# A change to a kernel

A Trainium2 kernel in raw Bass. Each change is traced through the code before it is run; then its result is given, and at the end why.

## The reference

~~~python
import numpy as np
import jax
import jax.numpy as jnp
def _softmax(x, axis=-1):
    return jax.nn.softmax(x, axis=axis)
def _gelu(x):
    return jax.nn.gelu(x, approximate=True)
def _silu(x):
    return jax.nn.silu(x)
def _sigmoid(x):
    return jax.nn.sigmoid(x)
def _layernorm(x, axis=-1, eps=1e-05):
    m = jnp.mean(x, axis=axis, keepdims=True)
    v = jnp.var(x, axis=axis, keepdims=True)
    return (x - m) / jnp.sqrt(v + eps)
def _scatter_add(tgt, idx, src, axis=0):
    return tgt.at[idx].add(src)
def _segment_sum(src, seg, n):
    return jax.ops.segment_sum(src, seg, n)
kernel_name = 'mk_rec_standalone_d1_rec_r8_4c93f6'
def setup_inputs(seed: int=0):
    np.random.seed(seed)
    _w = jnp.asarray
    def _rec_inputs():
        import jax
        import jax.numpy as jnp
        _rk = jax.random.key(seed)
        r_x = jax.random.bernoulli(jax.random.fold_in(_rk, 1), 0.0009984, (1024, 10202)).astype(jnp.float32)
        return r_x
    r_x = _rec_inputs()
    def _L0_rec_setup():
        import jax, jax.numpy as jnp
        import numpy as np
        VOCAB = 10202
        DIM = 32
        BATCH = 512
        key = jax.random.key(seed)
        k1, k2 = jax.random.split(key)
        x = (jax.random.uniform(k1, (BATCH, VOCAB), dtype=jnp.float32) < 0.001).astype(jnp.float32)
        w = jax.random.normal(k2, (VOCAB, DIM), dtype=jnp.float32) * 0.05
        b = jnp.zeros((DIM,), dtype=jnp.float32)
        return {'x': x, 'w': w, 'b': b}
    _L0_rec_all = _L0_rec_setup()
    _L0_rec_in = {k: v for k, v in _L0_rec_all.items() if k in ('w', 'b')}
    del _L0_rec_all
    return {'r_x': r_x, 'L0_rec_w': _L0_rec_in['w'], 'L0_rec_b': _L0_rec_in['b']}
def reference(r_x, L0_rec_w, L0_rec_b):
    import jax
    import jax.numpy as jnp
    def _L0_rec_ref(x, w, b):
        import jax, jax.numpy as jnp
        import numpy as np
        VOCAB = 10202
        DIM = 32
        BATCH = 512
        h = jax.nn.sigmoid(x @ w + b)
        y_pred = jax.nn.sigmoid(h @ w.T)
        return y_pred
    y = _L0_rec_ref(r_x, L0_rec_w, L0_rec_b)
    return y
_drawn_inputs = setup_inputs
def setup_inputs(seed=0):
    import zlib
    import numpy as np
    out = dict(_drawn_inputs(seed))
    spreads = {'L0_rec_b': (0.0, 2.0)}
    factors = {'r_x': 8.0}
    for name, (base, spread) in spreads.items():
        noise = np.random.default_rng([zlib.crc32(name.encode()), seed]).standard_normal(out[name].shape)
        drawn = base * np.exp(spread * noise) if base else spread * noise
        out[name] = jnp.asarray(drawn.astype(out[name].dtype))
    for name, factor in factors.items():
        out[name] = (out[name] * factor).astype(out[name].dtype)
    return out
~~~

## The kernel

This version passes the check below.

~~~python
import concourse.bass as bass
from concourse import mybir
from contextlib import ExitStack
def rec_autoencoder(nc: bass.Bass, x: bass.AP, w: bass.AP, b: bass.AP, y: bass.AP):
    f32 = mybir.dt.float32
    f32r = mybir.dt.float32r
    ALU = mybir.AluOpType
    ACT = mybir.ActivationFunctionType
    ROWS, V = x.shape
    D = w.shape[1]
    P = 128
    GROUPS = P // D
    TILES = ROWS // P
    BLOCKS = -(-V // P)
    LAST = V - (BLOCKS - 1) * P
    ROUND = 4
    ROUNDS = BLOCKS // ROUND
    CHUNK_ROUNDS = 4
    CHUNK = CHUNK_ROUNDS * ROUND * P
    CHUNKS = ROUNDS // CHUNK_ROUNDS
    BANK = 512
    PAIR = 2 * BANK
    PAIRS = -(-V // PAIR)
    BEHIND = 3
    LAG = 2
    SPLIT_AT = 4
    H_COPIES = 2
    TURNED = 4
    FILLS = BLOCKS // ROUND
    FILL_FROM = 6
    assert V > (PAIRS - 1) * PAIR and BLOCKS % (ROUND * CHUNK_ROUNDS) == 0 and ROUNDS == 2 * PAIRS
    x_tiles = x.rearrange("(t p) v -> t p v", p=P)
    y_tiles = y.rearrange("(t p) v -> t p v", p=P)
    def chunk_cols(c):
        return slice(c * CHUNK, min(V, (c + 1) * CHUNK))
    def pair_cols(k):
        return slice(k * PAIR, min(V, (k + 1) * PAIR))
    ctx = ExitStack()
    with ctx:
        def sb(name, shape, dt=f32):
            return ctx.enter_context(nc.sbuf_tensor(name, shape, dt))
        def pb(name, shape):
            return ctx.enter_context(nc.psum_tensor(name, shape, f32))
        def sem(name):
            return ctx.enter_context(nc.semaphore(name))
        x_sb = sb("x_sb", [P, 2 * CHUNKS, CHUNK])
        y_sb = sb("y_sb", [P, CHUNKS, CHUNK])
        w_sb = sb("w_sb", [P, BLOCKS, D])
        w_stack = sb("w_stack", [P, BLOCKS * P], f32r)
        turned = sb("turned", [P, TURNED, ROUND * P])
        quarters = sb("quarters", [P, P])
        h_sb = sb("h_sb", [P, 2, P])
        h_stack = sb("h_stack", [P, 2, P], f32r)
        bias = sb("bias", [P, 1])
        warm = sb("warm", [1, 1])
        ident = sb("ident", [P, P])
        same_d = sb("same_d", [P, P])
        parts = y_sb[:, :, :].rearrange("p a b -> p (a b)").rearrange("p (c g d) -> p c g d", g=GROUPS, d=D)
        turn_ps = [pb(f"turn_ps{i}", [P, BANK]) for i in range(2)]
        sum_ps = [pb(f"sum_ps{i}", [P, BANK]) for i in range(2)]
        logit_ps = [pb(f"logit_ps{i}", [P, PAIR]) for i in range(2)]
        w_loaded = sem("w_loaded")
        w_padded = sem("w_padded")
        bias_loaded = sem("bias_loaded")
        consts_ready = sem("consts_ready")
        pool_step = sem("pool_step")
        part_rounded = sem("part_rounded")
        part_left = sem("part_left")
        parts_copied = sem("parts_copied")
        w_turned = sem("w_turned")
        w_stacked_dve = sem("w_stacked_dve")
        w_stacked_act = sem("w_stacked_act")
        x_loaded = [sem(f"x_loaded{i}") for i in range(2 * CHUNKS)]
        round_turned = sem("round_turned")
        round_copied = sem("round_copied")
        round_summed = sem("round_summed")
        quarters_copied = sem("quarters_copied")
        sum_ready = sem("sum_ready")
        h_ready = sem("h_ready")
        h_split = sem("h_split")
        logits_ready = sem("logits_ready")
        probs_ready = sem("probs_ready")
        stored = [sem(f"stored{i}") for i in range(CHUNKS)]
        def fill_bank(f):
            return logit_ps[f // 2 % 2][:, f % 2 * BANK:(f % 2 + 1) * BANK]
        def fill_stack(f):
            return w_stack[:, f * BANK:(f + 1) * BANK]
        def fills_after(t, r):
            at = ROUNDS * t + r - FILL_FROM - 1
            return [at, at + 1] if at % 2 == 0 and 0 <= at < FILLS else []
        block = ctx.enter_context(nc.Block())
        @block.sync
        def _(sp):
            def load(t, parity, c):
                cols = chunk_cols(c)
                slot = parity * CHUNKS + c
                sp.dma_start(x_sb[:, slot, 0:cols.stop - cols.start],
                             x_tiles[t, :, cols]).then_inc(x_loaded[slot], 16)
            def store(t, k):
                if k % 2:
                    cols = chunk_cols(k // 2)
                    sp.wait_ge(probs_ready, PAIRS * t + k + 1)
                    sp.dma_start(y_tiles[t, :, cols],
                                 y_sb[:, k // 2, 0:cols.stop - cols.start]).then_inc(stored[k // 2], 16)
            def tile_step(t, parity, loads, stores, late_stores):
                for r in range(ROUNDS):
                    if loads and r % CHUNK_ROUNDS == CHUNK_ROUNDS - 1:
                        sp.wait_ge(round_turned, ROUNDS * t + r + 1)
                        load(t + 2, parity, r // CHUNK_ROUNDS)
                    if r % 2:
                        k = r // 2
                        if k < BEHIND and late_stores:
                            store(t - 2, PAIRS - BEHIND + k)
                        if k >= BEHIND and stores:
                            store(t - 1, k - BEHIND)
            for t in range(2):
                for c in range(CHUNKS):
                    load(t, t, c)
            tile_step(0, 0, True, False, False)
            tile_step(1, 1, True, True, False)
            with sp.Fori(0, (TILES - 4) // 2) as i:
                for e in range(2):
                    tile_step(2 * i + 2 + e, e, True, True, True)
            for t in range(TILES - 2, TILES):
                tile_step(t, t % 2, False, True, True)
            for k in range(BEHIND):
                store(TILES - 2, PAIRS - BEHIND + k)
            for k in range(PAIRS):
                store(TILES - 1, k)
            for c in range(CHUNKS):
                sp.wait_ge(stored[c], 16 * TILES)
        @block.gpsimd
        def _(pool):
            steps = [0]
            def step(ins):
                steps[0] += 1
                ins.then_inc(pool_step, 1)
                pool.wait_ge(pool_step, steps[0])
            nc.gpsimd.memset(w_sb[:, BLOCKS - 1, :], 0.0).then_inc(w_padded, 1)
            step(nc.gpsimd.memset(ident[:, :], 0.0))
            step(nc.gpsimd.affine_select(out=ident[:, :], in_=ident[:, :], compare_op=ALU.not_equal, fill=1.0,
                                         base=0, pattern=[[-1, P]], channel_multiplier=1))
            step(nc.gpsimd.memset(same_d[:, :], 0.0))
            for g in range(GROUPS):
                v = same_d[:, :].rearrange("p (g d) -> p g d", d=D)
                ins = nc.gpsimd.affine_select(out=v, in_=v, compare_op=ALU.not_equal, fill=1.0,
                                              base=-g * D, pattern=[[0, GROUPS], [-1, D]], channel_multiplier=1)
                if g < GROUPS - 1:
                    step(ins)
            ins.then_inc(consts_ready, 1)
        @block.scalar
        def _(act):
            def decode(t, k, first):
                cols = pair_cols(k)
                n = cols.stop - cols.start
                act.wait_ge(logits_ready, PAIRS * t + k + 1)
                if not first and k % 2 == 0:
                    act.wait_ge(stored[k // 2], 16 * t)
                at = k % 2 * PAIR
                nc.scalar.activation(y_sb[:, k // 2, at:at + n], logit_ps[k % 2][:, 0:n],
                                     ACT.Sigmoid).then_inc(probs_ready, 1)
            def encode(t, parity):
                act.wait_ge(sum_ready, t + 1)
                for out in (h_sb, h_stack):
                    nc.scalar.activation(out[:, parity, :], sum_ps[parity][:, 0:P], ACT.Sigmoid,
                                         bias=bias[:, 0:1]).then_inc(h_ready, 1)
            def fill(f):
                act.wait_ge(w_turned, f + 1)
                nc.scalar.copy(fill_stack(f), fill_bank(f)).then_inc(w_stacked_act, 1)
            def tile_step(t, parity):
                for k in range(PAIRS):
                    if k == 1:
                        encode(t - 1, parity)
                    if k < BEHIND:
                        decode(t - 2, PAIRS - BEHIND + k, False)
                    else:
                        decode(t - 1, k - BEHIND, False)
            act.dma_start(w_sb[:, 0:BLOCKS - 1, :],
                          w[0:(BLOCKS - 1) * P, :].rearrange("(c p) d -> p c d", p=P)).then_inc(w_loaded, 16)
            act.wait_ge(w_padded, 1)
            act.dma_start(w_sb[0:LAST, BLOCKS - 1, :], w[(BLOCKS - 1) * P:V, :]).then_inc(w_loaded, 16)
            for g in range(GROUPS):
                act.dma_start(bias[g * D:(g + 1) * D, 0:1], b.rearrange("(d o) -> d o", o=1)).then_inc(bias_loaded, 16)
            act.wait_ge(consts_ready, 1)
            nc.scalar.activation(warm[0:1, 0:1], ident[0:1, 0:1], ACT.Sigmoid)
            act.wait_ge(part_rounded, 1)
            nc.scalar.copy(parts[:, :, 2, :], parts[:, :, 0, :]).then_inc(parts_copied, 1)
            act.wait_ge(part_left, 1)
            nc.scalar.copy(parts[:, :, 3, :], parts[:, :, 1, :]).then_inc(parts_copied, 1)
            for r in range(ROUNDS):
                for f in fills_after(0, r)[1:]:
                    fill(f)
            for k in range(PAIRS):
                if k == 1:
                    act.wait_ge(bias_loaded, 16 * GROUPS)
                    encode(0, 0)
                for f in fills_after(1, 2 * k + 1)[1:]:
                    fill(f)
                if k >= BEHIND:
                    decode(0, k - BEHIND, True)
            for k in range(PAIRS):
                if k == 1:
                    encode(1, 1)
                if k < BEHIND:
                    decode(0, PAIRS - BEHIND + k, True)
                else:
                    decode(1, k - BEHIND, False)
            with act.Fori(0, (TILES - 4) // 2) as i:
                for e in range(2):
                    tile_step(2 * i + 3 + e, e)
            tile_step(TILES - 1, TILES % 2)
            decode(TILES - 2, PAIRS - BEHIND, False)
            encode(TILES - 1, (TILES - 1) % 2)
            for k in range(PAIRS - BEHIND + 1, PAIRS):
                decode(TILES - 2, k, False)
            for k in range(PAIRS):
                decode(TILES - 1, k, False)
        @block.vector
        def _(dve):
            def copy_round(t, r, first):
                slot = r % TURNED
                dve.wait_ge(round_turned, ROUNDS * t + r + 1)
                if not (first and r < TURNED):
                    dve.wait_ge(round_summed, ROUNDS * t + r + 1 - TURNED)
                if r < ROUNDS - 1:
                    nc.vector.tensor_copy(turned[:, slot, :], turn_ps[r % 2][:, :]).then_inc(round_copied, 1)
                else:
                    full = (ROUND - 1) * P
                    nc.vector.tensor_copy(turned[:, slot, 0:full], turn_ps[r % 2][:, 0:full])
                    nc.vector.tensor_copy(turned[0:LAST, slot, full:],
                                          turn_ps[r % 2][0:LAST, full:]).then_inc(round_copied, 1)
            def copy_quarters(t, parity, first):
                dve.wait_ge(round_summed, ROUNDS * (t + 1))
                if not first:
                    dve.wait_ge(sum_ready, t)
                nc.vector.tensor_copy(quarters[:, :], sum_ps[parity][:, 0:P]).then_inc(quarters_copied, 1)
            def split_h(t, parity):
                dve.wait_ge(h_ready, H_COPIES * (t + 1))
                low = h_stack[2 * D:4 * D, parity, :]
                nc.vector.tensor_tensor(low, h_sb[2 * D:4 * D, parity, :], low.bitcast(f32),
                                        ALU.subtract).then_inc(h_split, 1)
            def tile_step(t, parity, first):
                for r in range(ROUNDS):
                    copy_round(t, r, False)
                    if r == LAG - 1:
                        copy_quarters(t - 1, 1 - parity, first)
                    if r == SPLIT_AT:
                        split_h(t - 1, 1 - parity)
            def fill(f):
                dve.wait_ge(w_turned, f + 1)
                nc.vector.tensor_copy(fill_stack(f), fill_bank(f)).then_inc(w_stacked_dve, 1)
            for r in range(ROUNDS):
                copy_round(0, r, True)
                if r == LAG - 1:
                    dve.wait_ge(w_loaded, 32)
                    nc.vector.tensor_copy(parts[:, :, 0, :].bitcast(f32r), w_sb[:, :, :]).then_inc(part_rounded, 1)
                    dve.wait_ge(part_rounded, 1)
                    nc.vector.tensor_tensor(parts[:, :, 1, :], w_sb[:, :, :], parts[:, :, 0, :],
                                            ALU.subtract).then_inc(part_left, 1)
                for f in fills_after(0, r)[0:1]:
                    fill(f)
            for r in range(ROUNDS):
                copy_round(1, r, False)
                if r == LAG - 1:
                    copy_quarters(0, 0, True)
                if r == SPLIT_AT:
                    split_h(0, 0)
                for f in fills_after(1, r)[0:1]:
                    fill(f)
            with dve.Fori(0, (TILES - 2) // 2) as i:
                for e in range(2):
                    tile_step(2 * i + 2 + e, e, False)
            copy_quarters(TILES - 1, (TILES - 1) % 2, False)
            split_h(TILES - 1, (TILES - 1) % 2)
        @block.tensor
        def _(pe):
            def turn(t, parity, r):
                bank = turn_ps[r % 2]
                slot = parity * CHUNKS + r // CHUNK_ROUNDS
                for j in range(ROUND):
                    at = (r % CHUNK_ROUNDS * ROUND + j) * P
                    n = P if (r, j) != (ROUNDS - 1, ROUND - 1) else LAST
                    ins = nc.tensor.transpose(bank[0:n, j * P:(j + 1) * P], x_sb[:, slot, at:at + n], ident[:, :])
                ins.then_inc(round_turned, 1)
            def add_round(parity, r):
                for j in range(ROUND):
                    n = P if (r, j) != (ROUNDS - 1, ROUND - 1) else LAST
                    ins = nc.tensor.matmul(sum_ps[parity][j * D:(j + 1) * D, 0:P], w_sb[0:n, ROUND * r + j, :],
                                           turned[0:n, r % TURNED, j * P:(j + 1) * P],
                                           start=(r == 0), stop=(r == ROUNDS - 1))
                ins.then_inc(round_summed, 1)
            def add_quarters(t, parity):
                pe.wait_ge(quarters_copied, t + 1)
                nc.tensor.matmul(sum_ps[parity][:, 0:P], same_d[:, :], quarters[:, :],
                                 start=True, stop=True).then_inc(sum_ready, 1)
            def decode(t, parity, k, free):
                if k == 0:
                    pe.wait_ge(h_split, t + 1)
                if free:
                    pe.wait_ge(probs_ready, PAIRS * t + k - 1)
                cols = pair_cols(k)
                for at in range(cols.start, cols.stop, BANK):
                    n = min(BANK, cols.stop - at)
                    out = logit_ps[k % 2][:, at - cols.start:at - cols.start + n]
                    ins = nc.tensor.matmul(out, h_stack[:, parity, :], w_stack[:, at:at + n], start=True, stop=True)
                ins.then_inc(logits_ready, 1)
            def fill(f):
                if f == 0:
                    pe.wait_ge(part_left, 1)
                    pe.wait_ge(parts_copied, 2)
                if f >= 4:
                    pe.wait_ge(w_stacked_act if f % 2 else w_stacked_dve, f // 2 - 1)
                for j in range(ROUND):
                    lhs = parts[:, f * ROUND + j, :, :].rearrange("p g d -> p (g d)")
                    ins = nc.tensor.transpose(fill_bank(f)[:, j * P:(j + 1) * P], lhs, ident[:, :])
                ins.then_inc(w_turned, 1)
            def round_step(t, parity, use, r, started, reuse):
                if r % CHUNK_ROUNDS == 0:
                    pe.wait_ge(x_loaded[parity * CHUNKS + r // CHUNK_ROUNDS], 16 * use)
                if started or r >= LAG:
                    pe.wait_ge(round_copied, ROUNDS * t + r + 1 - LAG)
                turn(t, parity, r)
                if r >= LAG:
                    if r == LAG and reuse:
                        pe.wait_ge(h_ready, H_COPIES * (t - 1))
                    add_round(parity, r - LAG)
                elif started:
                    add_round(1 - parity, ROUNDS - LAG + r)
                if r == LAG + 1 and started:
                    add_quarters(t - 1, 1 - parity)
            pe.wait_ge(consts_ready, 1)
            for r in range(ROUNDS):
                if r == LAG:
                    pe.wait_ge(w_loaded, 32)
                round_step(0, 0, 1, r, False, False)
                for f in fills_after(0, r):
                    fill(f)
            for r in range(ROUNDS):
                round_step(1, 1, 1, r, True, False)
                for f in fills_after(1, r):
                    fill(f)
                if r % 2 and r // 2 >= BEHIND:
                    if r // 2 == BEHIND:
                        pe.wait_ge(w_stacked_dve, FILLS // 2)
                        pe.wait_ge(w_stacked_act, FILLS // 2)
                    decode(0, 0, r // 2 - BEHIND, r // 2 - BEHIND >= 2)
            with pe.Fori(0, (TILES - 2) // 2) as i:
                for e in range(2):
                    t = 2 * i + 2 + e
                    for r in range(ROUNDS):
                        round_step(t, e, i + 2, r, True, True)
                        if r % 2 and r // 2 < BEHIND:
                            decode(t - 2, e, PAIRS - BEHIND + r // 2, True)
                        if r % 2 and r // 2 >= BEHIND:
                            decode(t - 1, 1 - e, r // 2 - BEHIND, True)
            last = (TILES - 1) % 2
            pe.wait_ge(round_copied, ROUNDS * TILES)
            for r in range(ROUNDS - LAG, ROUNDS):
                add_round(last, r)
            decode(TILES - 2, 1 - last, PAIRS - BEHIND, True)
            add_quarters(TILES - 1, last)
            for k in range(PAIRS - BEHIND + 1, PAIRS):
                decode(TILES - 2, 1 - last, k, True)
            for k in range(PAIRS):
                decode(TILES - 1, last, k, True)
_INS = ['r_x', 'L0_rec_w', 'L0_rec_b']
def kernel(**inputs):
    import numpy as _np
    import concourse.bacc as _bacc
    from concourse import mybir as _mybir
    from concourse.bass_utils import run_bass_kernel_spmd as _run
    nc = _bacc.Bacc("TRN2", target_bir_lowering=False, num_devices=1)
    arrays, args = {}, []
    for name in _INS:
        a = _np.ascontiguousarray(inputs[name])
        arrays[f"in_{name}_dram"] = a
        args.append(nc.dram_tensor(f"in_{name}_dram", a.shape, _mybir.dt.from_np(a.dtype), kind="ExternalInput").ap())
    shape = inputs['r_x'].shape
    args.append(nc.dram_tensor("out_0_dram", shape, _mybir.dt.float32, kind="ExternalOutput").ap())
    rec_autoencoder(nc, *args)
    r = _run(nc, [arrays], core_ids=[0])
    return r.results[0]["out_0_dram"]
~~~

## The check

Each version is built for the chip and then run in the instruction-level simulator with its race detector on. The run must end, and the outputs must be finite and agree with the reference within bounds. A version can fail by a data race, a semaphore race, a deadlock, NaN or inf, wrong values, a read of memory that it has not written, or a refusal by the build. The simulator fills memory that was never written with NaN and refuses most reads of bytes that still belong to an earlier tile.

## Change 1, to the kernel above

~~~diff
--- before.py
+++ after.py
@@ -27,7 +27,12 @@
     H_COPIES = 2
     TURNED = 4
     FILLS = BLOCKS // ROUND
-    FILL_FROM = 6
+    PER_PART = BLOCKS
+    BACK = BANK // D
+    BACKS = BLOCKS // BACK
+    HALVES = 2
+    FULL = V // PER_PART
+    REST = V - FULL * PER_PART
     assert V > (PAIRS - 1) * PAIR and BLOCKS % (ROUND * CHUNK_ROUNDS) == 0 and ROUNDS == 2 * PAIRS
     x_tiles = x.rearrange("(t p) v -> t p v", p=P)
     y_tiles = y.rearrange("(t p) v -> t p v", p=P)
@@ -51,6 +56,7 @@
         quarters = sb("quarters", [P, P])
         h_sb = sb("h_sb", [P, 2, P])
         h_stack = sb("h_stack", [P, 2, P], f32r)
+        add_parts = sb("add_parts", [P, D], f32r)
         bias = sb("bias", [P, 1])
         warm = sb("warm", [1, 1])
         ident = sb("ident", [P, P])
@@ -64,12 +70,13 @@
         bias_loaded = sem("bias_loaded")
         consts_ready = sem("consts_ready")
         pool_step = sem("pool_step")
+        add_parts_ready = sem("add_parts_ready")
         part_rounded = sem("part_rounded")
         part_left = sem("part_left")
         parts_copied = sem("parts_copied")
         w_turned = sem("w_turned")
-        w_stacked_dve = sem("w_stacked_dve")
-        w_stacked_act = sem("w_stacked_act")
+        w_copied_dve = sem("w_copied_dve")
+        w_copied_act = sem("w_copied_act")
         x_loaded = [sem(f"x_loaded{i}") for i in range(2 * CHUNKS)]
         round_turned = sem("round_turned")
         round_copied = sem("round_copied")
@@ -81,13 +88,18 @@
         logits_ready = sem("logits_ready")
         probs_ready = sem("probs_ready")
         stored = [sem(f"stored{i}") for i in range(CHUNKS)]
-        def fill_bank(f):
+        w_loads = [(0, 96), (96, 112), (112, FULL)]
+        W_LOADS = len(w_loads) + 1
+        def half(i):
+            return slice(i * BLOCKS // HALVES, (i + 1) * BLOCKS // HALVES)
+        def w_bank(f):
             return logit_ps[f // 2 % 2][:, f % 2 * BANK:(f % 2 + 1) * BANK]
-        def fill_stack(f):
-            return w_stack[:, f * BANK:(f + 1) * BANK]
-        def fills_after(t, r):
-            at = ROUNDS * t + r - FILL_FROM - 1
-            return [at, at + 1] if at % 2 == 0 and 0 <= at < FILLS else []
+        def w_place(f):
+            if f < FILLS:
+                return w_stack[:, :].rearrange("k (p c) -> k c p", c=PER_PART)[:, f * ROUND:(f + 1) * ROUND, :]
+            return w_sb[:, (f - FILLS) * BACK:(f - FILLS + 1) * BACK, :]
+        def w_bank_as_placed(f):
+            return w_bank(f).rearrange("k (c p) -> k c p", c=ROUND if f < FILLS else BACK)
         block = ctx.enter_context(nc.Block())
         @block.sync
         def _(sp):
@@ -113,6 +125,14 @@
                             store(t - 2, PAIRS - BEHIND + k)
                         if k >= BEHIND and stores:
                             store(t - 1, k - BEHIND)
+            for n, (p0, p1) in enumerate(w_loads):
+                if n == 1:
+                    sp.wait_ge(w_padded, 1)
+                sp.dma_start(w_sb[p0:p1, :, :],
+                             w[p0 * PER_PART:p1 * PER_PART, :].rearrange("(p c) d -> p c d", c=PER_PART)
+                             ).then_inc(w_loaded, 16)
+            sp.dma_start(w_sb[FULL:FULL + 1, 0:REST, :],
+                         w[FULL * PER_PART:V, :].rearrange("(p c) d -> p c d", p=1)).then_inc(w_loaded, 16)
             for t in range(2):
                 for c in range(CHUNKS):
                     load(t, t, c)
@@ -136,7 +156,7 @@
                 steps[0] += 1
                 ins.then_inc(pool_step, 1)
                 pool.wait_ge(pool_step, steps[0])
-            nc.gpsimd.memset(w_sb[:, BLOCKS - 1, :], 0.0).then_inc(w_padded, 1)
+            nc.gpsimd.memset(w_sb[P - D:P, REST:PER_PART, :], 0.0).then_inc(w_padded, 1)
             step(nc.gpsimd.memset(ident[:, :], 0.0))
             step(nc.gpsimd.affine_select(out=ident[:, :], in_=ident[:, :], compare_op=ALU.not_equal, fill=1.0,
                                          base=0, pattern=[[-1, P]], channel_multiplier=1))
@@ -164,9 +184,6 @@
                 for out in (h_sb, h_stack):
                     nc.scalar.activation(out[:, parity, :], sum_ps[parity][:, 0:P], ACT.Sigmoid,
                                          bias=bias[:, 0:1]).then_inc(h_ready, 1)
-            def fill(f):
-                act.wait_ge(w_turned, f + 1)
-                nc.scalar.copy(fill_stack(f), fill_bank(f)).then_inc(w_stacked_act, 1)
             def tile_step(t, parity):
                 for k in range(PAIRS):
                     if k == 1:
@@ -175,27 +192,22 @@
                         decode(t - 2, PAIRS - BEHIND + k, False)
                     else:
                         decode(t - 1, k - BEHIND, False)
-            act.dma_start(w_sb[:, 0:BLOCKS - 1, :],
-                          w[0:(BLOCKS - 1) * P, :].rearrange("(c p) d -> p c d", p=P)).then_inc(w_loaded, 16)
-            act.wait_ge(w_padded, 1)
-            act.dma_start(w_sb[0:LAST, BLOCKS - 1, :], w[(BLOCKS - 1) * P:V, :]).then_inc(w_loaded, 16)
             for g in range(GROUPS):
                 act.dma_start(bias[g * D:(g + 1) * D, 0:1], b.rearrange("(d o) -> d o", o=1)).then_inc(bias_loaded, 16)
             act.wait_ge(consts_ready, 1)
             nc.scalar.activation(warm[0:1, 0:1], ident[0:1, 0:1], ACT.Sigmoid)
-            act.wait_ge(part_rounded, 1)
-            nc.scalar.copy(parts[:, :, 2, :], parts[:, :, 0, :]).then_inc(parts_copied, 1)
-            act.wait_ge(part_left, 1)
-            nc.scalar.copy(parts[:, :, 3, :], parts[:, :, 1, :]).then_inc(parts_copied, 1)
-            for r in range(ROUNDS):
-                for f in fills_after(0, r)[1:]:
-                    fill(f)
+            for i in range(HALVES):
+                act.wait_ge(part_rounded, i + 1)
+                nc.scalar.copy(parts[:, half(i), 2, :], parts[:, half(i), 0, :]).then_inc(parts_copied, 1)
+                act.wait_ge(part_left, i + 1)
+                nc.scalar.copy(parts[:, half(i), 3, :], parts[:, half(i), 1, :]).then_inc(parts_copied, 1)
+            for f in range(1, FILLS + BACKS, 2):
+                act.wait_ge(w_turned, f + 1)
+                nc.scalar.copy(w_place(f), w_bank_as_placed(f)).then_inc(w_copied_act, 1)
             for k in range(PAIRS):
                 if k == 1:
                     act.wait_ge(bias_loaded, 16 * GROUPS)
                     encode(0, 0)
-                for f in fills_after(1, 2 * k + 1)[1:]:
-                    fill(f)
                 if k >= BEHIND:
                     decode(0, k - BEHIND, True)
             for k in range(PAIRS):
@@ -246,27 +258,28 @@
                         copy_quarters(t - 1, 1 - parity, first)
                     if r == SPLIT_AT:
                         split_h(t - 1, 1 - parity)
-            def fill(f):
-                dve.wait_ge(w_turned, f + 1)
-                nc.vector.tensor_copy(fill_stack(f), fill_bank(f)).then_inc(w_stacked_dve, 1)
+            dve.wait_ge(consts_ready, 1)
+            nc.vector.tensor_copy(add_parts[0:2 * D, :], same_d[0:2 * D, 0:D])
+            nc.vector.memset(add_parts[2 * D:P, :], 0.0).then_inc(add_parts_ready, 1)
+            dve.wait_ge(w_loaded, 16 * W_LOADS)
+            for i in range(HALVES):
+                high = parts[:, half(i), 0, :]
+                nc.vector.tensor_copy(high.bitcast(f32r), w_sb[:, half(i), :]).then_inc(part_rounded, 1)
+                dve.wait_ge(part_rounded, i + 1)
+                nc.vector.tensor_tensor(parts[:, half(i), 1, :], w_sb[:, half(i), :], high,
+                                        ALU.subtract).then_inc(part_left, 1)
             for r in range(ROUNDS):
+                if r == LAG:
+                    for f in range(0, FILLS + BACKS, 2):
+                        dve.wait_ge(w_turned, f + 1)
+                        nc.vector.tensor_copy(w_place(f), w_bank_as_placed(f)).then_inc(w_copied_dve, 1)
                 copy_round(0, r, True)
-                if r == LAG - 1:
-                    dve.wait_ge(w_loaded, 32)
-                    nc.vector.tensor_copy(parts[:, :, 0, :].bitcast(f32r), w_sb[:, :, :]).then_inc(part_rounded, 1)
-                    dve.wait_ge(part_rounded, 1)
-                    nc.vector.tensor_tensor(parts[:, :, 1, :], w_sb[:, :, :], parts[:, :, 0, :],
-                                            ALU.subtract).then_inc(part_left, 1)
-                for f in fills_after(0, r)[0:1]:
-                    fill(f)
             for r in range(ROUNDS):
                 copy_round(1, r, False)
                 if r == LAG - 1:
                     copy_quarters(0, 0, True)
                 if r == SPLIT_AT:
                     split_h(0, 0)
-                for f in fills_after(1, r)[0:1]:
-                    fill(f)
             with dve.Fori(0, (TILES - 2) // 2) as i:
                 for e in range(2):
                     tile_step(2 * i + 2 + e, e, False)
@@ -304,16 +317,28 @@
                     out = logit_ps[k % 2][:, at - cols.start:at - cols.start + n]
                     ins = nc.tensor.matmul(out, h_stack[:, parity, :], w_stack[:, at:at + n], start=True, stop=True)
                 ins.then_inc(logits_ready, 1)
-            def fill(f):
-                if f == 0:
-                    pe.wait_ge(part_left, 1)
-                    pe.wait_ge(parts_copied, 2)
-                if f >= 4:
-                    pe.wait_ge(w_stacked_act if f % 2 else w_stacked_dve, f // 2 - 1)
-                for j in range(ROUND):
-                    lhs = parts[:, f * ROUND + j, :, :].rearrange("p g d -> p (g d)")
-                    ins = nc.tensor.transpose(fill_bank(f)[:, j * P:(j + 1) * P], lhs, ident[:, :])
-                ins.then_inc(w_turned, 1)
+            def turn_w():
+                for f in range(FILLS + BACKS):
+                    if f * HALVES % FILLS == 0 and f < FILLS:
+                        done = f * HALVES // FILLS + 1
+                        pe.wait_ge(part_left, done)
+                        pe.wait_ge(parts_copied, 2 * done)
+                    if f == FILLS:
+                        pe.wait_ge(add_parts_ready, 1)
+                        pe.wait_ge(w_copied_dve, FILLS // 2)
+                        pe.wait_ge(w_copied_act, FILLS // 2)
+                    elif f >= 4:
+                        pe.wait_ge(w_copied_act if f % 2 else w_copied_dve, f // 2 - 1)
+                    if f < FILLS:
+                        for j in range(ROUND):
+                            lhs = parts[:, f * ROUND + j, :, :].rearrange("p g d -> p (g d)")
+                            ins = nc.tensor.transpose(w_bank(f)[:, j * P:(j + 1) * P], lhs, ident[:, :])
+                    else:
+                        for j in range(BACK):
+                            at = ((f - FILLS) * BACK + j) * P
+                            ins = nc.tensor.matmul(w_bank(f)[:, j * D:(j + 1) * D], w_stack[:, at:at + P],
+                                                   add_parts[:, :], start=True, stop=True)
+                    ins.then_inc(w_turned, 1)
             def round_step(t, parity, use, r, started, reuse):
                 if r % CHUNK_ROUNDS == 0:
                     pe.wait_ge(x_loaded[parity * CHUNKS + r // CHUNK_ROUNDS], 16 * use)
@@ -331,18 +356,13 @@
             pe.wait_ge(consts_ready, 1)
             for r in range(ROUNDS):
                 if r == LAG:
-                    pe.wait_ge(w_loaded, 32)
+                    turn_w()
+                    pe.wait_ge(w_copied_dve, (FILLS + BACKS + 1) // 2)
+                    pe.wait_ge(w_copied_act, (FILLS + BACKS) // 2)
                 round_step(0, 0, 1, r, False, False)
-                for f in fills_after(0, r):
-                    fill(f)
             for r in range(ROUNDS):
                 round_step(1, 1, 1, r, True, False)
-                for f in fills_after(1, r):
-                    fill(f)
                 if r % 2 and r // 2 >= BEHIND:
-                    if r // 2 == BEHIND:
-                        pe.wait_ge(w_stacked_dve, FILLS // 2)
-                        pe.wait_ge(w_stacked_act, FILLS // 2)
                     decode(0, 0, r // 2 - BEHIND, r // 2 - BEHIND >= 2)
             with pe.Fori(0, (TILES - 2) // 2) as i:
                 for e in range(2):
~~~

### Trace

1. Hunks, in order.
 - Constants: PER_PART=80, BACK=16, BACKS=5, HALVES=2, FULL=127, REST=42. V=10202, BLOCKS=80, LAST=90, ROUNDS=FILLS=20.
 - New `add_parts` [128,32] f32r and `add_parts_ready`; `w_stacked_*` become `w_copied_*`; helpers `half`, `w_bank`, `w_place`, `w_bank_as_placed`.
 - SP: four loads of `w_sb` in layout row = p*80+c, on `w_loaded`.
 - Pool: the memset covers `w_sb[96:128, 42:80, :]`.
 - ACT: its w loads go; plane copies run in halves; odd f of 25 are copied before tile 0's encode.
 - DVE: builds `add_parts`, splits w in halves, copies even f at r == LAG.
 - PE: `turn_w()` at r == LAG, 20 transpose groups and 5 matmul groups; the old fills and waits go.

2. Loads. `w_loads` is (0,96), (96,112), (112,127), then partition 127 with 42 rows: 127*80=10160, and 10160+42=10202. Every vocabulary row is read once. Could the zero fill land on loaded data? The memset touches partitions 96 to 127; the first load ends at 95, and `if n == 1: sp.wait_ge(w_padded, 1)` precedes every other load. Columns 42:80 of partition 127 stay zero. Four loads share one semaphore, but its only wait is `dve.wait_ge(w_loaded, 16 * W_LOADS)` = 64, the full total, so partial counts cannot satisfy it. The memset is ordered before DVE's read through `w_padded`, SP and the later loads.

3. Split. `half(0)` is 0:40, `half(1)` is 40:80. DVE writes plane 0, waits `part_rounded >= i+1`, then writes plane 1 and increments `part_left`. ACT copies plane 0 to 2 and plane 1 to 3, each behind the matching wait, so `parts_copied` reaches 2 after the first half and 4 after the second. In PE, `f * HALVES % FILLS == 0` holds at f=0 (done=1: 1 and 2) and f=10 (done=2: 2 and 4). Groups 0..9 read blocks 0..39 and groups 10..19 read 40..79. That agrees with the halves.

4. Do the transposed columns reach the right vocabulary index? Group f, piece j transposes `parts[:, 4f+j, :, :]`, giving bank[gd, j*128+p] for row p*80+c with c=4f+j. `w_place(f)` views `w_stack` as "k (p c) -> k c p", column p*80+c; the bank view is "k (c p) -> k c p" with c=4, p=128. Both are [128,4,128]. For f=0, p=1, c=3 the destination is column 83, row 83 of w. For f=19, p=127, c=79 it is column 10239, a zero. DVE and ACT write disjoint c values, interleaved in memory; their element sets do not meet.

5. Back groups. f=20..24, j=0..15 multiply `w_stack[:, at:at + P]`, at=((f-20)*16+j)*128, by `add_parts`. With K=128, M=128, N=32, out[m,d] = sum over k of w_stack[k, at+m]*add_parts[k,d]. `same_d[k,d]` is 1 where k%32 == d, so rows 0..63 give high + low, and rows 64..127 are zero. The result is w[128c'+m, d], exactly the block layout `add_round` reads as `w_sb[0:n, ROUND * r + j, :]`. The last block is at=10112 and its rows from 90 are zero. Precision: the factors are 1 or 0 and high plus low adds in fp32. The low plane is written through f32r too, as decode already uses. Output columns are 16*32=512, one bank.

6. `start=True` on sixteen matmuls in one bank clears written-bits of earlier columns. Does that lose them? The Trainium skill's PSUM page says only the bits clear, not the data, and nothing accumulates here. It closes.

7. Bank reuse. Banks repeat every four groups. f=4 waits `w_copied_dve >= 1` (f=0 copied); f=5 waits act 1 (f=1); f=19 waits act 8, and f=15 is ACT's eighth copy. f=20 waits 10 and 10: DVE's even 0..18 and ACT's odd 1..19 are ten each, so the whole `w_stack` is written before the first back matmul. f=22 needs dve 10, f=18 being the tenth; f=23 needs act 10, f=19; f=24 needs dve 11, f=20 being the eleventh. Right.

8. Overwriting `w_sb`: DVE's f=20 copy and ACT's f=21 copy wait on `w_turned` 21 and 22. PE reached those only after `part_left >= 2`, which follows both DVE reads of `w_sb`. ACT itself never reads it. The final waits `(FILLS + BACKS + 1) // 2` = 13 and 12 match range(0,25,2) and range(1,25,2). The removed `w_loaded` wait on PE is replaced by these, so `add_round(0, 0)` sees complete weights.

9. Deadlock? PE turns rounds 0 and 1 on `consts_ready` and `x_loaded[0]` alone; SP issues x loads after a wait only on Pool. DVE performs the split first, then copies rounds 0 and 1, then the 13 w copies, then `copy_round(0, 2, True)`. PE enters `turn_w` after turning 1, and its waits are on `add_parts_ready`, the split, ACT's plane copies and w copies. None of those depends on PE beyond what is issued: DVE needs `round_turned` 2, already sent. ACT goes from the warm activation to the plane copies and 12 w copies without needing `sum_ready`. After `turn_w`, PE needs `round_copied >= 1`, and DVE needs `round_turned` 3. The chain moves on.

10. Removed waits before `decode(0, 0, 0, False)`: its w operands and banks need the w copies done. PE waited 13 and 12 in tile 0, ahead in its own stream. `parts` aliases `y_sb`; ACT's first decode write needs `logits_ready`, sent after all of `turn_w`, and PE's wait on `part_left` covers DVE's accesses.

11. `add_parts`. DVE waits `consts_ready`, which the last affine_select increments after each earlier Pool step was waited for. Rows 0:64 come from a copy, rows 64:128 from a memset that carries the increment. Is the copy covered? The skill says VectorE is strict FIFO and a next op that is held starts only when the pipe empties; further, PE's `w_copied_dve >= 10` comes from much later DVE work. Starts at partitions 0 and 64, 64 rows each, are sound; no instruction here has two SBUF inputs in different quadrants.

12. Operand legality. Both back-matmul operands are f32r, like decode's. The rounding copies write f32r. `memset(add_parts[2 * D:P, :], 0.0)` is the sole memset with an f32r output; the Trainium skill does not say whether one is allowed. Zero needs no rounding and the dtype is 4 bytes wide, but the builder's acceptance remains the open point. DVE and ACT, not Pool, read PSUM.

13. Names and space: `fills_after`, `FILL_FROM` and `fill` have no remaining use. SBUF grows by 128 bytes; PSUM keeps its 8 banks.

14. Weighing. No race, cycle or wrong index was found. The riskiest new access is the in-place rewrite of `w_sb` read by `add_round`, closed by the pair of `w_copied_*` waits of 13 and 12 after `turn_w()`. The residual doubt is a build refusal of the f32r memset. The forecast is a pass.

Verdict before the run: it passes the check (chance of passing: 79 in 100).

### Result

The version was refused by the build.

~~~text
AssertionError: memset: ap has dtype dt.float32r, which MEMSET cannot write (the compiler back end fails NEFF generation with NCC_IXCG864, an ISA check); memset a float32 bitcast of the access pattern instead, ap.bitcast(dt.float32), which fills it with the constant's float32 bits (a float32r matmul truncates the low 12 mantissa bits of whatever the tile holds)
  line 400, in kernel: rec_autoencoder(nc, *args)
  line 230, in rec_autoencoder: @block.vector
  line 263, in _: nc.vector.memset(add_parts[2 * D:P, :], 0.0).then_inc(add_parts_ready, 1)
~~~

## Trying a fix

Step 12 named this doubt: line 263's memset writes `add_parts[2 * D:P, :]`, declared f32r, and the message says MEMSET cannot write dt.float32r. A repair must supply those zeros through an allowed rounding writer; `ident[2 * D:P, 0:D]` already holds them. The other memsets write f32.

~~~diff
--- before.py
+++ after.py
@@ -261,5 +261,5 @@
             dve.wait_ge(consts_ready, 1)
             nc.vector.tensor_copy(add_parts[0:2 * D, :], same_d[0:2 * D, 0:D])
-            nc.vector.memset(add_parts[2 * D:P, :], 0.0).then_inc(add_parts_ready, 1)
+            nc.vector.tensor_copy(add_parts[2 * D:P, :], ident[2 * D:P, 0:D]).then_inc(add_parts_ready, 1)
             dve.wait_ge(w_loaded, 16 * W_LOADS)
             for i in range(HALVES):
~~~

Rows 64 to 127 of `ident` are zero in columns 0 to 31, and `consts_ready` already covers that tile. A `tensor_copy` from f32 to f32r is the form the row above and the w split use, so it should build. The risk left is a fault that the refusal hid, in the rearranged copies or the back matmuls; the shapes and semaphore counts agree, so a pass is likely. Chance of passing: 85 in 100.

The patched version failed with a data race.

~~~text
RaceCondition: Serialization hazard (Pool instruction with Q7 core 0 writing SBUF partitions 96-111 then Pool instruction with Q7 core 6 writing SBUF partitions 96-111): the earlier instruction is Pool instruction #5 and engine Pool is only synchronized with Pool instructions through #4 when the current instruction issues; two Q7 cores both reading, or both writing, the same 16 SBUF partitions at the same time can corrupt data and hang the Pool engine (seen on trn2 hardware). Make the Pool engine wait for the earlier instruction's completion before it issues the current one.
Earlier instruction:
I-325 :  PL Memset out=[dt.float32@w_sb_set+247104:[[2560, 32], [1, 1216]]] mode=Const constant=0  update:S[w_padded]++1
Current instruction:
I-326 :  PL Memset out=[dt.float32@ident_set:[[128, 128], [1, 128]]] mode=Const constant=0  update:S[pool_step]++1
~~~

### A second try, on top of the first

The refusal is gone; a fault that it hid now shows. The message names two Pool memsets: instruction #5, I-325, into `w_sb` with 32 partitions, and I-326 into `ident` with 128. Change 1 starts the first at `P - D`, 96. Cores are counted from the operand's start partition, so core 0 writes 96-111 there, while core 6 writes 96-111 for `ident`. The old memset started at partition 0, which gave both the same cores. The first increments only `w_padded`, for which Pool never waits; only the later ones pass through `step`. Pool must wait for that completion before the `ident` memset. Starting at partition 0 instead would make `w_sb[0:96]` overlap the first load, which waits for nothing. The remaining Pool instructions start at 0 and are stepped.

~~~diff
--- before.py
+++ after.py
@@ -158,4 +158,5 @@
                 pool.wait_ge(pool_step, steps[0])
             nc.gpsimd.memset(w_sb[P - D:P, REST:PER_PART, :], 0.0).then_inc(w_padded, 1)
+            pool.wait_ge(w_padded, 1)
             step(nc.gpsimd.memset(ident[:, :], 0.0))
             step(nc.gpsimd.affine_select(out=ident[:, :], in_=ident[:, :], compare_op=ALU.not_equal, fill=1.0,
~~~

The wait holds `ident`'s memset until the padding memset has completed, so no two cores meet on partitions 96 to 111. `w_padded` gets one increment and is never lowered, so SP's wait for 1 is unaffected and no cycle arises. The run stopped early, at a Pool instruction, so a later fault in the w copies or the back matmuls could still show; their counts and indices agree on paper. Chance of passing: 85 in 100.

The patched version passed the check.

The pass confirms both mends in the simulator: zeros copied from `ident` build, and the wait ends the Pool hazard (not run on a chip). The patch cures the fault, giving up the overlap of the padding memset with Pool's next one. Try 2's "are stepped" is false of the last `affine_select`: it increments `consts_ready` instead, harmlessly, since no Pool instruction follows it. Try 1's "must supply those zeros through an allowed rounding writer" is too strict: the message itself offers a memset of a float32 bitcast of the access pattern.

## Why change 1 failed

For the refusal the deciding rule is the message's: the dtype of memset's output is judged, whatever the constant. Before change 1 no f32r tile was filled with a constant; copies, activations or the subtraction wrote them.

Equal starts had protected these memsets.

On a chip. The build refuses this version, so no program exists and nothing reaches a chip.

The trace in hindsight. Step 12 reached the exact line, calling it "the sole memset with an f32r output", and left the builder's acceptance as "the open point". Its argument, "Zero needs no rounding and the dtype is 4 bytes wide", bears on whether the value would be right, not on whether MEMSET may have that output dtype. The printed code offered a warning: no memset of the passing kernel has an f32r output.

Step 14's "No race, cycle or wrong index was found" missed the second fault. Step 2 ordered the padding memset against the loads and against DVE's read, but not against the Pool instruction behind it. The other Pool instructions that have a successor go through `step`, while this memset does not, and change 1 moved its start partition.

Step 11 leans partly on the emptying of the VectorE pipe. The Trainium skill's VectorE page warns that this DRAIN is not a data-visibility fence, so it does not show that the unincremented copy has landed. The later `w_copied_dve` wait is the better reason given there. The patched version keeps that first copy, still without an increment of its own, and passed the check. The counts in steps 3, 7 and 8 hold.

To carry over. When a change adds or moves a memset, check the dtype of the access pattern that it writes, since float32r is refused whatever the constant, while a float32 bitcast of the same tile is allowed. For any Pool compute instruction, check the start partitions of its operands against those of the Pool instructions that no wait or explicit drain separates from it, and put a wait or an explicit drain between two where the starts differ and both read, or both write, overlapping partitions.
